# Bias terms applied by selector matmuls for a whole PSUM parity at once, with a new bank layout and re-spread input matmuls on TensorE

A Trainium2 kernel in raw Bass, reviewed for correctness before it was run.

## The reference

~~~python
import numpy as np
import jax
import jax.numpy as jnp
def _softmax(x, axis=-1):
    return jax.nn.softmax(x, axis=axis)
def _gelu(x):
    return jax.nn.gelu(x, approximate=True)
def _silu(x):
    return jax.nn.silu(x)
def _sigmoid(x):
    return jax.nn.sigmoid(x)
def _layernorm(x, axis=-1, eps=1e-05):
    m = jnp.mean(x, axis=axis, keepdims=True)
    v = jnp.var(x, axis=axis, keepdims=True)
    return (x - m) / jnp.sqrt(v + eps)
def _scatter_add(tgt, idx, src, axis=0):
    return tgt.at[idx].add(src)
def _segment_sum(src, seg, n):
    return jax.ops.segment_sum(src, seg, n)
kernel_name = 'mk_cond_resid_d2_seqx_r4_062244'
def setup_inputs(seed: int=0):
    np.random.seed(seed)
    _w = jnp.asarray
    def _rec_inputs():
        import jax
        import jax.numpy as jnp
        _rk = jax.random.key(seed)
        x = -0.000125 + 0.9999 * jax.random.normal(jax.random.fold_in(_rk, 1), (8, 512, 256), jnp.float32)
        _lenS = 512 - jax.random.randint(jax.random.fold_in(_rk, 7), (8,), 0, max(1, 512 // 4) + 1, jnp.int32)
        _lenS2 = 512 - jax.random.randint(jax.random.fold_in(_rk, 8), (8,), 0, max(1, 512 // 4) + 1, jnp.int32)
        cond_1024 = -0.00493535 + 1.00056 * jax.random.normal(jax.random.fold_in(_rk, 11), (8, 256), jnp.float32)
        return (x, cond_1024)
    x, cond_1024 = _rec_inputs()
    def _L0_cond_setup():
        import jax, jax.numpy as jnp
        import numpy as np
        import math
        D = 256
        H = 256
        key = jax.random.key(seed)
        k1, k2, k3, k4 = jax.random.split(key, 4)
        x = jax.random.normal(k1, (64, 128, D), dtype=jnp.float32)
        h0 = jax.random.normal(k2, (64, H), dtype=jnp.float32)
        Wx = jax.random.normal(k3, (D, 4 * H), dtype=jnp.float32) / math.sqrt(D)
        Wh = jax.random.normal(k4, (H, 4 * H), dtype=jnp.float32) / math.sqrt(H)
        b = jnp.zeros((4 * H,), dtype=jnp.float32)
        return {'x': x, 'h0': h0, 'Wx': Wx, 'Wh': Wh, 'b': b}
    _L0_cond_all = _L0_cond_setup()
    _L0_cond_in = {k: v for k, v in _L0_cond_all.items() if k in ('Wx', 'Wh', 'b')}
    del _L0_cond_all
    def _L1_cond_setup():
        import jax, jax.numpy as jnp
        import numpy as np
        INPUT_DIM = 256
        LATENT_DIM = 256
        key = jax.random.key(seed)
        ks = jax.random.split(key, 8)
        B, T = (64, 128)
        concat_dim = INPUT_DIM + LATENT_DIM
        s = lambda fan_in: 1.0 / np.sqrt(fan_in)
        return {'x': jax.random.normal(ks[0], (B, T, INPUT_DIM), dtype=jnp.float32), 'h0': jax.random.normal(ks[1], (B, LATENT_DIM), dtype=jnp.float32), 'w_W': jax.random.uniform(ks[2], (concat_dim, 2 * LATENT_DIM), jnp.float32, -s(concat_dim), s(concat_dim)), 'w_b': jax.random.uniform(ks[3], (2 * LATENT_DIM,), jnp.float32, -s(concat_dim), s(concat_dim)), 'wx_W': jax.random.uniform(ks[4], (INPUT_DIM, LATENT_DIM), jnp.float32, -s(INPUT_DIM), s(INPUT_DIM)), 'wx_b': jax.random.uniform(ks[5], (LATENT_DIM,), jnp.float32, -s(INPUT_DIM), s(INPUT_DIM)), 'wh_W': jax.random.uniform(ks[6], (LATENT_DIM, LATENT_DIM), jnp.float32, -s(LATENT_DIM), s(LATENT_DIM)), 'wh_b': jax.random.uniform(ks[7], (LATENT_DIM,), jnp.float32, -s(LATENT_DIM), s(LATENT_DIM))}
    _L1_cond_all = _L1_cond_setup()
    _L1_cond_in = {k: v for k, v in _L1_cond_all.items() if k in ('w_W', 'w_b', 'wx_W', 'wx_b', 'wh_W', 'wh_b')}
    del _L1_cond_all
    return {'x': x, 'cond_1024': cond_1024, 'L0_cond_Wx': _L0_cond_in['Wx'], 'L0_cond_Wh': _L0_cond_in['Wh'], 'L0_cond_b': _L0_cond_in['b'], 'L1_cond_w_W': _L1_cond_in['w_W'], 'L1_cond_w_b': _L1_cond_in['w_b'], 'L1_cond_wx_W': _L1_cond_in['wx_W'], 'L1_cond_wx_b': _L1_cond_in['wx_b'], 'L1_cond_wh_W': _L1_cond_in['wh_W'], 'L1_cond_wh_b': _L1_cond_in['wh_b']}
def reference(x, cond_1024, L0_cond_Wx, L0_cond_Wh, L0_cond_b, L1_cond_w_W, L1_cond_w_b, L1_cond_wx_W, L1_cond_wx_b, L1_cond_wh_W, L1_cond_wh_b):
    import jax
    import jax.numpy as jnp
    def _L0_cond_ref(x, h0, Wx, Wh, b):
        import jax, jax.numpy as jnp
        import numpy as np
        import math
        D = 256
        H = 256
        Hdim = h0.shape[1]
        xW = jnp.einsum('ntd,dk->ntk', x, Wx) + b
        c0 = jnp.zeros_like(h0)
        def step(carry, xw_t):
            prev_h, prev_c = carry
            a = xw_t + prev_h @ Wh
            i = jax.nn.sigmoid(a[:, :Hdim])
            f = jax.nn.sigmoid(a[:, Hdim:2 * Hdim])
            o = jax.nn.sigmoid(a[:, 2 * Hdim:3 * Hdim])
            g = jnp.tanh(a[:, 3 * Hdim:])
            next_c = f * prev_c + i * g
            next_h = o * jnp.tanh(next_c)
            return ((next_h, next_c), next_h)
        xW_t = jnp.swapaxes(xW, 0, 1)
        _, hs = jax.lax.scan(step, (h0, c0), xW_t)
        hn = jnp.swapaxes(hs, 0, 1)
        return hn
    def _L1_cond_ref(x, h0, w_W, w_b, wx_W, wx_b, wh_W, wh_b):
        import jax, jax.numpy as jnp
        import numpy as np
        INPUT_DIM = 256
        LATENT_DIM = 256
        xT = jnp.swapaxes(x, 0, 1)
        def step(h, x_t):
            fused = jax.nn.sigmoid(jnp.concatenate([x_t, h], axis=-1) @ w_W + w_b)
            hidden_state, output_state = jnp.split(fused, 2, axis=-1)
            memory_state = x_t @ wx_W + wx_b + hidden_state * (h @ wh_W + wh_b)
            h_new = output_state * h + (1.0 - output_state) * jnp.tanh(memory_state)
            return (h_new, h_new)
        _, hs = jax.lax.scan(step, h0, xT)
        return jnp.swapaxes(hs, 0, 1)
    x = x + _L0_cond_ref(x, cond_1024, L0_cond_Wx, L0_cond_Wh, L0_cond_b)
    x = x + _L1_cond_ref(x, cond_1024, L1_cond_w_W, L1_cond_w_b, L1_cond_wx_W, L1_cond_wx_b, L1_cond_wh_W, L1_cond_wh_b)
    return x
_drawn_inputs = setup_inputs
def setup_inputs(seed=0):
    import zlib
    import numpy as np
    out = dict(_drawn_inputs(seed))
    spreads = {'L0_cond_b': (0.0, 0.1)}
    factors = {'L1_cond_w_b': 8.0, 'L1_cond_wh_b': 3.902}
    for name, (base, spread) in spreads.items():
        noise = np.random.default_rng([zlib.crc32(name.encode()), seed]).standard_normal(out[name].shape)
        drawn = base * np.exp(spread * noise) if base else spread * noise
        out[name] = jnp.asarray(drawn.astype(out[name].dtype))
    for name, factor in factors.items():
        out[name] = (out[name] * factor).astype(out[name].dtype)
    return out
~~~

## The kernel before

This version passed the check below.

~~~python
import concourse.bass as bass
from concourse import mybir
from contextlib import ExitStack
def recurrent_layers(nc, x, state0, wx0, wh0, b0, wx1, wh1, b1, out):
    F32 = mybir.dt.float32
    F16 = mybir.dt.float16
    ALU = mybir.AluOpType
    ACT = mybir.ActivationFunctionType
    AX = mybir.AxisListType
    P = 128
    STEPS = 512
    B = 8
    K = 2
    S = K * B
    PART = 2
    SP = K * PART * B
    CH = 4
    CHUNK = CH * S
    BODY = 2 * CH
    LAG = BODY
    M0, M1 = 8, 6
    G, I, F, O = [6, 7], [0, 1], [2, 3], [4, 5]
    HID, OUT, CAND, MEM = [0, 1], [2, 3], [4, 5], [4, 5]
    VS = 64.0
    WS = 64.0
    ACC = VS * WS
    ctx = ExitStack()
    with ctx:
        def sb(name, shape, dt=F32):
            return ctx.enter_context(nc.sbuf_tensor(name, shape, dt))
        def sem(name):
            return ctx.enter_context(nc.semaphore(name))
        xs = sb("xs", [P, STEPS * S])
        stage = sb("stage", [P, 2 * K * (M0 + M1) * P])
        WCOLS = {"wx0": M0 * P, "wh0": M0 * P, "wx1": M1 * P, "wh1": M1 * P}
        wparts = {n: sb(n + "_parts", [P, PART, K, c], F16) for n, c in WCOLS.items()}
        NB = M0 + 8
        bias = sb("bias", [P, NB])
        bias_hi = sb("bias_hi", [P, NB], F16)
        bias_lo = sb("bias_lo", [P, NB], F16)
        bias_mv = sb("bias_mv", [P, NB, CH, PART, B], F16)
        ones = sb("ones", [P, P])
        ident = sb("ident", [P, P], F16)
        cond = sb("cond", [P, S])
        x_parts = sb("x_parts", [P, 2, CH, K, PART, B], F16)
        x1_parts = sb("x1_parts", [P, 2, CH, K, PART, B], F16)
        h0_parts = sb("h0_parts", [P, K, PART, B], F16)
        h1_parts = sb("h1_parts", [P, K, PART, B], F16)
        h0_all = sb("h0_all", [P, BODY, S])
        h1_all = sb("h1_all", [P, BODY, S])
        z_g = sb("z_g", [P, S])
        z_i = sb("z_i", [P, S])
        z_f = sb("z_f", [P, S])
        z_o = sb("z_o", [P, S])
        g_new = sb("g_new", [P, S])
        i_gate = sb("i_gate", [P, S])
        o_gate = sb("o_gate", [P, S])
        cell_pairs = [sb(f"cell_pairs{i}", [P, 2 * S + 2]) for i in range(2)]
        f_pairs = sb("f_pairs", [P, 2 * S])
        t_cell = sb("t_cell", [P, S])
        z_hid = sb("z_hid", [P, S])
        z_out = sb("z_out", [P, S])
        mem_pairs = sb("mem_pairs", [P, 2, CH, S, 2])
        hid_pairs = sb("hid_pairs", [P, 2 * S])
        mem = sb("mem", [P, 2 * S])
        u_gate = sb("u_gate", [P, S])
        keep = sb("keep", [P, S])
        fresh = sb("fresh", [P, S])
        t_mem = sb("t_mem", [P, S])
        new = sb("new", [P, S])
        def bank(name):
            return ctx.enter_context(nc.psum_tensor(name, [P, 512], F32))
        WIDTH = CH * PART * B
        b_i = [bank(f"b_i_out_mem{i}") for i in range(2)]
        b_f = [bank(f"b_f_cand{i}") for i in range(2)]
        b_go = [bank(f"b_g_o{i}") for i in range(2)]
        b_hid = [bank(f"b_hid{i}") for i in range(2)]
        def cols(banks, first, tiles):
            return [t[:, first * WIDTH:(first + tiles) * WIDTH]
                    .rearrange("p (t m q b) -> p t m q b", t=CH, m=tiles, q=PART) for t in banks]
        s_i, s_out, s_mem = cols(b_i, 0, 2), cols(b_i, 2, 2), cols(b_i, 4, 2)
        s_f, s_cand = cols(b_f, 0, 2), cols(b_f, 2, 2)
        s_g, s_o, s_hid = cols(b_go, 0, 2), cols(b_go, 2, 2), cols(b_hid, 0, 2)
        dma_x0, dma_x, dma_small = sem("dma_x0"), sem("dma_x"), sem("dma_small")
        dma_w = {n: sem("dma_" + n) for n in WCOLS}
        out_stored = sem("out_stored")
        ident_set, ident_ready = sem("ident_set"), sem("ident_ready")
        hi_ready, lo_ready = sem("hi_ready"), sem("lo_ready")
        factors_zero = sem("factors_zero")
        bias_split, bias_ready = sem("bias_split"), sem("bias_ready")
        state_hi, state_ready = sem("state_hi"), sem("state_ready")
        h0_ready, h0_whole = sem("h0_ready"), sem("h0_whole")
        g_summed, i_summed, f_summed, o_summed = sem("g_summed"), sem("i_summed"), sem("f_summed"), sem("o_summed")
        z_g_ready, z_i_ready, z_f_ready, z_o_ready = sem("z_g_ready"), sem("z_i_ready"), sem("z_f_ready"), sem("z_o_ready")
        gi_ready, cell_tanh = sem("gi_ready"), sem("cell_tanh")
        cell_terms, cell_ready = sem("cell_terms"), sem("cell_ready")
        h1_ready, h1_whole = sem("h1_ready"), sem("h1_whole")
        hid_summed, cand_summed, out_summed = sem("hid_summed"), sem("cand_summed"), sem("out_summed")
        z_hid_ready, z_out_ready = sem("z_hid_ready"), sem("z_out_ready")
        mem_terms = sem("mem_terms")
        out_gate_ready, mem_tanh = sem("out_gate_ready"), sem("mem_tanh")
        mem_ready, new_ready = sem("mem_ready"), sem("new_ready")
        x_hi, x_split, x_used = sem("x_hi"), sem("x_split"), sem("x_used")
        x1_ready, x1_hi, x1_split, x1_used = sem("x1_ready"), sem("x1_hi"), sem("x1_split"), sem("x1_used")
        mem_summed, xm_ready, out_ready = sem("mem_summed"), sem("xm_ready"), sem("out_ready")
        STAGE_AT, at = {}, 0
        for n, c in WCOLS.items():
            STAGE_AT[n] = at
            at += K * c
        def staged(n):
            return stage[:, STAGE_AT[n]:STAGE_AT[n] + K * WCOLS[n]].rearrange("p (k c) -> p k c", k=K)
        SPLITS = [("wx0", 0, 4 * K * P), ("wh0", 0, 4 * K * P), ("wx1", 0, 3 * K * P), ("wh1", 0, 3 * K * P)]
        DONE = {n: 1 + max(i for i, s in enumerate(SPLITS) if s[0] == n) for n in WCOLS}
        FIRST = 16
        block = ctx.enter_context(nc.Block())
        LOOP_FROM, LOOP_TO = 2 * BODY, STEPS - BODY
        def slots(eng, slot, twice=False):
            for t in range(LOOP_FROM):
                slot(0, 0, t)
            with eng.Fori(LOOP_FROM // BODY, LOOP_TO // BODY, 1) as turn:
                base, base_c = eng.snap(turn * BODY), eng.snap(turn * (BODY // CH))
                more = [eng.snap(turn * (2 * BODY))] if twice else []
                for t in range(BODY):
                    slot(base, base_c, t, *more)
            for t in range(LOOP_TO, STEPS + LAG + 1):
                slot(0, 0, t)
        def when(base, t):
            return None if not isinstance(base, int) else t
        def chunk_of(c0, c):
            return xs[:, bass.ds(c0 * CHUNK + c * CHUNK, CHUNK)]
        def pair(t, par, q):
            return t[:, par].rearrange("p t k q b -> p q (t k) b")[:, q]
        def odd(t):
            return t[:, :].rearrange("p (s two) -> p s two", two=2)[:, :, 1]
        def cell_of(t):
            return cell_pairs[t % 2][:, 1:1 + 2 * S].rearrange("p (s two) -> p s two", two=2)[:, :, 0]
        @block.sync
        def _(sp):
            def rows(a, lo, hi):
                return a[:, lo:hi]
            sp.dma_start(staged("wx0"), wx0).then_inc(dma_w["wx0"], 16)
            sp.dma_start(xs[:, 0:FIRST * S], rows(x, 0, FIRST * S)).then_inc(dma_x0, 16)
            sp.dma_start(staged("wh0"), wh0).then_inc(dma_w["wh0"], 16)
            sp.dma_start(staged("wx1"), wx1).then_inc(dma_w["wx1"], 16)
            sp.dma_start(staged("wh1"), wh1).then_inc(dma_w["wh1"], 16)
            sp.dma_start(xs[:, FIRST * S:], rows(x, FIRST * S, STEPS * S)).then_inc(dma_x, 16)
            W = BODY * S
            with sp.Fori(0, STEPS // BODY, 1) as n:
                sp.wait_ge(out_ready, n * 2 + 2)
                sp.dma_start(out[:, bass.ds(n * W, W)], xs[:, bass.ds(n * W, W)]).then_inc(out_stored, 16)
            sp.wait_ge(out_stored, 16 * (STEPS // BODY))
        @block.gpsimd
        def _(pool):
            pool.dma_start(cond[:, :], state0).then_inc(dma_small, 16)
            pool.dma_start(bias[:, 0:M0], b0).then_inc(dma_small, 16)
            pool.dma_start(bias[:, M0:NB], b1).then_inc(dma_small, 16)
            pool.memset(f_pairs[:, :], 0.0)
            pool.memset(hid_pairs[:, :], 0.0).then_inc(factors_zero, 1)
            pool.memset(ones[:, :], WS).then_inc(ident_set, 1)
            pool.wait_ge(ident_set, 1)
            pool.affine_select(out=ident[:, :], in_=ones[:, :], compare_op=ALU.is_equal, fill=0.0,
                               base=0, pattern=[[-1, P]], channel_multiplier=1).then_inc(ident_ready, 1)
        @block.scalar
        def _(act):
            def x_high(c, b4):
                act.activation(pair(x_parts, c % 2, 0), chunk_of(b4, c).rearrange("p (a b) -> p a b", b=B),
                               ACT.Copy, scale=VS).then_inc(x_hi, 1)
            act.wait_ge(dma_x0, 16)
            for c in range(2):
                x_high(c, 0)
            for n, lo, hi in SPLITS:
                act.wait_ge(dma_w[n], 16)
                act.activation(wparts[n][:, 0, :, lo:hi], staged(n)[:, :, lo:hi], ACT.Copy, scale=WS).then_inc(hi_ready, 1)
            act.wait_ge(factors_zero, 1)
            def tanh(out_, in_, scale=1 / ACC):
                return act.activation(out_, in_, ACT.Tanh, scale=scale)
            def sigmoid(out_, in_, scale=1 / ACC):
                return act.activation(out_, in_, ACT.Sigmoid, scale=scale)
            def slot(base, b4, t):
                n = when(base, t)
                u = t - LAG
                c, tt = t // CH, t % CH
                l0 = n is None or n < STEPS
                l1 = n is None or LAG <= n < STEPS + LAG
                if l0:
                    act.wait_ge(z_g_ready, base + t + 1)
                    tanh(g_new[:, :], z_g[:, :])
                    act.wait_ge(z_i_ready, base + t + 1)
                    sigmoid(i_gate[:, :], z_i[:, :]).then_inc(gi_ready, 1)
                    act.wait_ge(z_f_ready, base + t + 1)
                    sigmoid(odd(f_pairs), z_f[:, :]).then_inc(cell_terms, 1)
                    act.wait_ge(z_o_ready, base + t + 1)
                    sigmoid(o_gate[:, :], z_o[:, :])
                    act.wait_ge(cell_ready, base + t + 1)
                    tanh(t_cell[:, :], cell_of(t + 1), 1.0).then_inc(cell_tanh, 1)
                if l1:
                    act.wait_ge(z_hid_ready, base + u + 1)
                    sigmoid(odd(hid_pairs), z_hid[:, :]).then_inc(mem_terms, 1)
                if l1:
                    act.wait_ge(z_out_ready, base + u + 1)
                    sigmoid(u_gate[:, :], z_out[:, :]).then_inc(out_gate_ready, 1)
                    sigmoid(fresh[:, :], z_out[:, :], -1 / ACC)
                    act.wait_ge(mem_ready, base + u + 1)
                    tanh(t_mem[:, :], odd(mem)).then_inc(mem_tanh, 1)
                if tt == 1 and (n is None or c + 2 < STEPS // CH):
                    act.wait_ge(x_used, b4 + c + 1)
                    x_high(c + 2, b4)
                if tt == 0 and (n is None or 1 <= c <= STEPS // CH):
                    if n is None or c > 2:
                        act.wait_ge(x1_used, b4 + c - 2)
                    act.wait_ge(x1_ready, b4 + c)
                    act.activation(pair(x1_parts, (c - 1) % 2, 0), chunk_of(b4, c - 1).rearrange("p (a b) -> p a b", b=B),
                                   ACT.Copy, scale=VS).then_inc(x1_hi, 1)
            slots(act, slot)
        @block.vector
        def _(dve):
            V = nc.vector
            def parts(t, q):
                return t.rearrange("p k q b -> p q k b")[:, q]
            def add_parts(z, sums, done):
                V.tensor_reduce(z.rearrange("p (m b) -> p m b", b=B), sums.rearrange("p m q b -> p m b q"),
                                AX.X, ALU.add).then_inc(done, 1)
            def heads(t):
                return t.rearrange("p (k b) -> p k b", k=K)
            def pairs_of(t):
                return cell_pairs[t % 2][:, 1:1 + 2 * S].rearrange("p (s two) -> p s two", two=2)
            def steps_of(t, c):
                first = (c % 2) * CH
                return t[:, first:first + CH, :].rearrange("p t s -> p (t s)")
            dve.wait_ge(dma_small, 48)
            for pairs in cell_pairs:
                V.memset(pairs[:, :], 0.0)
            c3 = heads(cond[:, :])
            V.tensor_scalar_mul(parts(h0_parts, 0), c3, VS)
            V.tensor_scalar_mul(parts(h1_parts, 0), c3, VS)
            V.tensor_scalar_mul(h1_all[:, (LAG - 1) % BODY, :], cond[:, :], VS).then_inc(state_hi, 1)
            V.tensor_scalar_mul(bias_hi[:, :], bias[:, :], WS).then_inc(bias_split, 1)
            dve.wait_ge(state_hi, 1)
            for h in (h0_parts, h1_parts):
                V.scalar_tensor_tensor(out=parts(h, 1), in0=c3, scalar=VS, in1=parts(h, 0),
                                       op0=ALU.mult, op1=ALU.subtract).then_inc(state_ready, 1)
            dve.wait_ge(bias_split, 1)
            V.scalar_tensor_tensor(out=bias_lo[:, :], in0=bias[:, :], scalar=WS, in1=bias_hi[:, :],
                                   op0=ALU.mult, op1=ALU.subtract).then_inc(bias_split, 1)
            dve.wait_ge(bias_split, 2)
            for q, src in ((0, bias_hi), (1, bias_lo)):
                for s in range(CH):
                    ins = V.tensor_copy(bias_mv[:, :, s, q, :], src[:, :].unsqueeze(2).to_broadcast([P, NB, B]))
            ins.then_inc(bias_ready, 1)
            def low(i):
                n, lo, hi = SPLITS[i]
                dve.wait_ge(hi_ready, i + 1)
                for k in range(K):
                    ins = V.scalar_tensor_tensor(out=wparts[n][:, 1, k, lo:hi], in0=staged(n)[:, k, lo:hi], scalar=WS,
                                                 in1=wparts[n][:, 0, k, lo:hi], op0=ALU.mult, op1=ALU.subtract)
                ins.then_inc(lo_ready, 1)
            def x_low(c, b4):
                dve.wait_ge(x_hi, b4 + c + 1)
                V.scalar_tensor_tensor(out=pair(x_parts, c % 2, 1),
                                       in0=chunk_of(b4, c).rearrange("p (a b) -> p a b", b=B), scalar=VS,
                                       in1=pair(x_parts, c % 2, 0), op0=ALU.mult, op1=ALU.subtract).then_inc(x_split, 1)
            dve.wait_ge(dma_x0, 16)
            for c in range(2):
                x_low(c, 0)
            for i in range(len(SPLITS)):
                low(i)
            dve.wait_ge(dma_x, 16)
            def slot(base, b4, t, base2=0):
                n = when(base, t)
                u = t - LAG
                i0, i1 = t % BODY, (t - 1) % BODY
                c, tt = t // CH, t % CH
                l0 = n is None or n < STEPS
                l1 = n is None or LAG <= n < STEPS + LAG
                l1_before = n is None or LAG < n <= STEPS + LAG
                more_x = n is None or c + 2 < STEPS // CH
                have_x1 = n is None or 1 <= c <= STEPS // CH
                g0, g1 = c % 2, (c - LAG // CH) % 2
                if l1_before:
                    dve.wait_ge(mem_tanh, base + u)
                    V.scalar_tensor_tensor(out=new[:, :], in0=fresh[:, :], scalar=VS, in1=t_mem[:, :],
                                           op0=ALU.mult, op1=ALU.mult).then_inc(new_ready, 1)
                    dve.wait_ge(new_ready, base + u)
                    V.tensor_tensor(parts(h1_parts, 0), heads(new[:, :]), heads(keep[:, :]), ALU.add)
                    V.tensor_tensor(h1_all[:, i1, :], new[:, :], keep[:, :], ALU.add).then_inc(h1_whole, 1)
                if l0:
                    dve.wait_ge(g_summed, base + t + 1)
                    add_parts(z_g[:, :], s_g[g0][:, tt], z_g_ready)
                    dve.wait_ge(i_summed, base + t + 1)
                    add_parts(z_i[:, :], s_i[g0][:, tt], z_i_ready)
                if l1_before:
                    dve.wait_ge(h1_whole, base + u)
                    V.tensor_tensor(parts(h1_parts, 1), heads(h1_all[:, i1, :]), parts(h1_parts, 0),
                                    ALU.subtract).then_inc(h1_ready, 1)
                if l0:
                    dve.wait_ge(f_summed, base + t + 1)
                    add_parts(z_f[:, :], s_f[g0][:, tt], z_f_ready)
                here = chunk_of(b4, c - 1) if have_x1 else None
                if tt == 0 and have_x1:
                    V.tensor_tensor(here, steps_of(h0_all, c - 1), here, ALU.add).then_inc(x1_ready, 1)
                if tt == 1 and have_x1:
                    dve.wait_ge(x1_hi, b4 + c)
                    V.scalar_tensor_tensor(out=pair(x1_parts, (c - 1) % 2, 1), in0=here.rearrange("p (a b) -> p a b", b=B),
                                           scalar=VS, in1=pair(x1_parts, (c - 1) % 2, 0), op0=ALU.mult,
                                           op1=ALU.subtract).then_inc(x1_split, 1)
                if tt == 2 and more_x:
                    x_low(c + 2, b4)
                if (tt == 3 and (n is None or 3 <= c)) or (n is not None and n == STEPS + LAG):
                    result = chunk_of(b4, c - 3)
                    V.scalar_tensor_tensor(out=result, in0=steps_of(h1_all, c - 3), scalar=1 / VS, in1=result,
                                           op0=ALU.mult, op1=ALU.add).then_inc(out_ready, 1)
                if l0:
                    dve.wait_ge(o_summed, base + t + 1)
                    add_parts(z_o[:, :], s_o[g0][:, tt], z_o_ready)
                    dve.wait_ge(gi_ready, base + t + 1)
                    V.tensor_tensor(pairs_of(t)[:, :, 1], i_gate[:, :], g_new[:, :], ALU.mult).then_inc(cell_terms, 1)
                    dve.wait_ge(cell_terms, base2 + 2 * t + 2)
                    V.tensor_tensor_scan(out=cell_pairs[(t + 1) % 2][:, 0:2 * S], data0=f_pairs[:, :],
                                         data1=cell_pairs[t % 2][:, 1:1 + 2 * S], initial=0.0,
                                         op0=ALU.mult, op1=ALU.add).then_inc(cell_ready, 1)
                if l1:
                    dve.wait_ge(hid_summed, base + u + 1)
                    add_parts(z_hid[:, :], s_hid[g1][:, tt], z_hid_ready)
                    dve.wait_ge(cand_summed, base + u + 1)
                    V.tensor_reduce(mem_pairs[:, g1, tt, :, 0].rearrange("p (m b) -> p m b", b=B),
                                    s_cand[g1][:, tt].rearrange("p m q b -> p m b q"), AX.X, ALU.add).then_inc(mem_terms, 1)
                    dve.wait_ge(out_summed, base + u + 1)
                    add_parts(z_out[:, :], s_out[g1][:, tt], z_out_ready)
                if l0:
                    dve.wait_ge(cell_tanh, base + t + 1)
                    V.scalar_tensor_tensor(out=parts(h0_parts, 0), in0=heads(o_gate[:, :]), scalar=VS,
                                           in1=heads(t_cell[:, :]), op0=ALU.mult, op1=ALU.mult)
                    V.tensor_tensor(h0_all[:, i0, :], o_gate[:, :], t_cell[:, :], ALU.mult).then_inc(h0_whole, 1)
                if l1:
                    dve.wait_ge(mem_terms, base2 + 2 * u + 2)
                    V.tensor_tensor_scan(out=mem[:, :], data0=hid_pairs[:, :],
                                         data1=mem_pairs[:, g1, tt].rearrange("p s two -> p (s two)"), initial=0.0,
                                         op0=ALU.mult, op1=ALU.add).then_inc(mem_ready, 1)
                if l0:
                    dve.wait_ge(h0_whole, base + t + 1)
                    V.scalar_tensor_tensor(out=parts(h0_parts, 1), in0=heads(h0_all[:, i0, :]), scalar=VS,
                                           in1=parts(h0_parts, 0), op0=ALU.mult, op1=ALU.subtract).then_inc(h0_ready, 1)
                if l1:
                    dve.wait_ge(out_gate_ready, base + u + 1)
                    V.tensor_tensor(keep[:, :], u_gate[:, :], h1_all[:, i1, :], ALU.mult)
                if tt == 2 and have_x1:
                    dve.wait_ge(mem_summed, b4 + c)
                    V.tensor_reduce(mem_pairs[:, (c - 1) % 2, :, :, 1].rearrange("p t (m b) -> p (t m) b", b=B),
                                    s_mem[(c - 1) % 2].rearrange("p t m q b -> p (t m) b q"), AX.X, ALU.add).then_inc(xm_ready, 1)
            slots(dve, slot, twice=True)
        @block.tensor
        def _(pe):
            def mm(o, w, rhs, start=False):
                return nc.tensor.matmul(o, w, rhs, start=start, stop=True, skip_group_check=True)
            def tile(n, q, k, m):
                return wparts[n][:, q, k, m * P:(m + 1) * P]
            def first_layer(par):
                return [(s_g[par], j, "go", m, m) for j, m in enumerate(G)] + \
                       [(s_i[par], j, "i", m, m) for j, m in enumerate(I)] + \
                       [(s_f[par], j, "f", m, m) for j, m in enumerate(F)] + \
                       [(s_o[par], j, "go", m, m) for j, m in enumerate(O)]
            def second_layer(par):
                return [(s_mem[par], j, "i", m, M0 + 6 + j) for j, m in enumerate(MEM)] + \
                       [(s_hid[par], j, "hid", m, M0 + m) for j, m in enumerate(HID)] + \
                       [(s_out[par], j, "i", m, M0 + m) for j, m in enumerate(OUT)] + \
                       [(s_cand[par], j, "f", None, M0 + m) for j, m in enumerate(CAND)]
            def inputs(rows, matrix, values, begun):
                for sums, j, in_bank, m, b in rows:
                    o = sums[:, :, j].rearrange("p t q b -> p t (q b)")
                    ins = mm(o, ident[:, :], bias_mv[:, b].rearrange("p t q b -> p t (q b)"), in_bank not in begun)
                    begun.add(in_bank)
                    if m is None:
                        continue
                    for q in range(PART):
                        for k in range(K):
                            ins = mm(o, tile(matrix, q, k, m), values[:, :, k].rearrange("p t q b -> p t (q b)"))
                return ins
            def recurrent(sums, tiles, matrix, h):
                for j, m in enumerate(tiles):
                    for q in range(PART):
                        for k in range(K):
                            ins = mm(sums[:, j].rearrange("p q b -> p (q b)"), tile(matrix, q, k, m),
                                     h[:, k].rearrange("p q b -> p (q b)"))
                return ins
            pe.wait_ge(ident_ready, 1)
            pe.wait_ge(bias_ready, 1)
            pe.wait_ge(hi_ready, DONE["wx0"])
            pe.wait_ge(lo_ready, DONE["wx0"])
            pe.wait_ge(x_split, 1)
            inputs(first_layer(0), "wx0", x_parts[:, 0], set()).then_inc(x_used, 1)
            pe.wait_ge(hi_ready, len(SPLITS))
            pe.wait_ge(lo_ready, len(SPLITS))
            pe.wait_ge(state_ready, 2)
            def slot(base, b4, t):
                n = when(base, t)
                u = t - LAG
                c, tt = t // CH, t % CH
                g0, g1 = c % 2, (c - LAG // CH) % 2
                if n is None or n < STEPS:
                    if n != 0:
                        pe.wait_ge(h0_ready, base + t)
                    recurrent(s_g[g0][:, tt], G, "wh0", h0_parts).then_inc(g_summed, 1)
                    recurrent(s_i[g0][:, tt], I, "wh0", h0_parts).then_inc(i_summed, 1)
                    recurrent(s_f[g0][:, tt], F, "wh0", h0_parts).then_inc(f_summed, 1)
                    pe.wait_ge(z_g_ready, base + t + 1)
                    recurrent(s_o[g0][:, tt], O, "wh0", h0_parts).then_inc(o_summed, 1)
                if n is None or LAG <= n < STEPS + LAG:
                    if n != LAG:
                        pe.wait_ge(h1_ready, base + u)
                    recurrent(s_hid[g1][:, tt], HID, "wh1", h1_parts).then_inc(hid_summed, 1)
                    if n is None or n < STEPS:
                        pe.wait_ge(z_f_ready, base + t + 1)
                    recurrent(s_cand[g1][:, tt], CAND, "wh1", h1_parts).then_inc(cand_summed, 1)
                    recurrent(s_out[g1][:, tt], OUT, "wh1", h1_parts).then_inc(out_summed, 1)
                more = n is None or c + 1 < STEPS // CH
                other = (c + 1) % 2
                if more and tt == 0:
                    pe.wait_ge(x_split, b4 + c + 2)
                    inputs(first_layer(other)[:4], "wx0", x_parts[:, other], set())
                if more and tt == 1:
                    inputs(first_layer(other)[4:], "wx0", x_parts[:, other], {"i", "go"}).then_inc(x_used, 1)
                if n is None or 1 <= c <= STEPS // CH:
                    rows = second_layer(other)
                    begun = {"i", "f"} if more else set()
                    if tt == 2:
                        pe.wait_ge(x1_split, b4 + c)
                        inputs(rows[:2], "wx1", x1_parts[:, other], begun).then_inc(mem_summed, 1)
                        inputs(rows[2:4], "wx1", x1_parts[:, other], begun)
                    if tt == 3:
                        pe.wait_ge(xm_ready, b4 + c)
                        inputs(rows[4:], "wx1", x1_parts[:, other], begun | {"i"}).then_inc(x1_used, 1)
            slots(pe, slot)
def kernel(x, cond_1024, L0_cond_Wx, L0_cond_Wh, L0_cond_b, L1_cond_w_W, L1_cond_w_b,
           L1_cond_wx_W, L1_cond_wx_b, L1_cond_wh_W, L1_cond_wh_b):
    import numpy as np
    import concourse.bacc as bacc
    from concourse import mybir as _mybir
    from concourse.bass_utils import run_bass_kernel_spmd
    n, steps, d = x.shape
    p, k = 128, d // 128
    def matrix(w):
        w = np.asarray(w)
        return np.ascontiguousarray(w.reshape(k, p, -1).transpose(1, 0, 2))
    def column(b):
        return np.asarray(b).reshape(-1, p).T
    w_W = np.asarray(L1_cond_w_W)
    arrays = {
        "x": np.ascontiguousarray(np.asarray(x).reshape(n, steps, k, p).transpose(3, 1, 2, 0)).reshape(p, -1),
        "state0": np.ascontiguousarray(np.asarray(cond_1024).reshape(n, k, p).transpose(2, 1, 0)).reshape(p, -1),
        "wx0": matrix(L0_cond_Wx), "wh0": matrix(L0_cond_Wh),
        "b0": np.ascontiguousarray(column(L0_cond_b)),
        "wx1": matrix(np.concatenate([w_W[:d], np.asarray(L1_cond_wx_W)], axis=1)),
        "wh1": matrix(np.concatenate([w_W[d:], np.asarray(L1_cond_wh_W)], axis=1)),
        "b1": np.ascontiguousarray(np.concatenate(
            [column(L1_cond_w_b), column(L1_cond_wh_b), column(L1_cond_wx_b)], axis=1)),
    }
    nc = bacc.Bacc("TRN2", target_bir_lowering=False, num_devices=1)
    args = [nc.dram_tensor(name, a.shape, _mybir.dt.float32, kind="ExternalInput").ap() for name, a in arrays.items()]
    out = nc.dram_tensor("out", [p, steps * k * n], _mybir.dt.float32, kind="ExternalOutput").ap()
    recurrent_layers(nc, *args, out)
    r = run_bass_kernel_spmd(nc, [arrays], core_ids=[0])
    got = np.asarray(r.results[0]["out"]).reshape(p, steps, k, n)
    return np.ascontiguousarray(got.transpose(3, 1, 2, 0)).reshape(n, steps, d)
~~~

## The change

The identity-matrix bias matmuls, one per output tile, are replaced by eight matmuls per chunk. Bias rows in fp16 high and low halves are multiplied by a 0/1 selector, which seeds the q = 0 accumulation columns of every tile of one PSUM parity. Output-gate sums get their own bank and hidden-gate sums share the g bank, so the output-gate matmuls no longer wait for `z_g_ready`. The input products are cut into smaller runs placed before and after the second layer's recurrent matmuls, to fill TensorE's waiting time.

~~~diff
--- before.py
+++ after.py
@@ -1,8 +1,8 @@
 import concourse.bass as bass
 from concourse import mybir
 from contextlib import ExitStack
-def recurrent_layers(nc, x, state0, wx0, wh0, b0, wx1, wh1, b1, out):
+def recurrent_layers(nc, x, state0, wx0, wh0, wx1, wh1, biases, out):
     F32 = mybir.dt.float32
     F16 = mybir.dt.float16
     ALU = mybir.AluOpType
     ACT = mybir.ActivationFunctionType
@@ -33,15 +33,13 @@
         xs = sb("xs", [P, STEPS * S])
         stage = sb("stage", [P, 2 * K * (M0 + M1) * P])
         WCOLS = {"wx0": M0 * P, "wh0": M0 * P, "wx1": M1 * P, "wh1": M1 * P}
         wparts = {n: sb(n + "_parts", [P, PART, K, c], F16) for n, c in WCOLS.items()}
-        NB = M0 + 8
-        bias = sb("bias", [P, NB])
-        bias_hi = sb("bias_hi", [P, NB], F16)
-        bias_lo = sb("bias_lo", [P, NB], F16)
-        bias_mv = sb("bias_mv", [P, NB, CH, PART, B], F16)
-        ones = sb("ones", [P, P])
-        ident = sb("ident", [P, P], F16)
+        NB, LOW = M0 + M1 + K, 32
+        bias = sb("bias", [2 * LOW, P])
+        bias_rows = sb("bias_rows", [2 * LOW, P], F16)
+        ones = sb("ones", [2 * LOW, NB, CH, B], F16)
+        chosen = sb("chosen", [2 * LOW, NB, CH, B], F16)
         cond = sb("cond", [P, S])
         x_parts = sb("x_parts", [P, 2, CH, K, PART, B], F16)
         x1_parts = sb("x1_parts", [P, 2, CH, K, PART, B], F16)
         h0_parts = sb("h0_parts", [P, K, PART, B], F16)
@@ -72,20 +70,22 @@
             return ctx.enter_context(nc.psum_tensor(name, [P, 512], F32))
         WIDTH = CH * PART * B
         b_i = [bank(f"b_i_out_mem{i}") for i in range(2)]
         b_f = [bank(f"b_f_cand{i}") for i in range(2)]
-        b_go = [bank(f"b_g_o{i}") for i in range(2)]
-        b_hid = [bank(f"b_hid{i}") for i in range(2)]
+        b_g = [bank(f"b_g_hid{i}") for i in range(2)]
+        b_o = [bank(f"b_o{i}") for i in range(2)]
+        BANKS = [(b_i, 3 * K), (b_f, 2 * K), (b_g, 2 * K), (b_o, K)]
         def cols(banks, first, tiles):
             return [t[:, first * WIDTH:(first + tiles) * WIDTH]
                     .rearrange("p (t m q b) -> p t m q b", t=CH, m=tiles, q=PART) for t in banks]
-        s_i, s_out, s_mem = cols(b_i, 0, 2), cols(b_i, 2, 2), cols(b_i, 4, 2)
-        s_f, s_cand = cols(b_f, 0, 2), cols(b_f, 2, 2)
-        s_g, s_o, s_hid = cols(b_go, 0, 2), cols(b_go, 2, 2), cols(b_hid, 0, 2)
+        s_i, s_out, s_mem = cols(b_i, 0, K), cols(b_i, K, K), cols(b_i, 2 * K, K)
+        s_f, s_cand = cols(b_f, 0, K), cols(b_f, K, K)
+        s_g, s_hid = cols(b_g, 0, K), cols(b_g, K, K)
+        s_o = cols(b_o, 0, K)
         dma_x0, dma_x, dma_small = sem("dma_x0"), sem("dma_x"), sem("dma_small")
         dma_w = {n: sem("dma_" + n) for n in WCOLS}
         out_stored = sem("out_stored")
-        ident_set, ident_ready = sem("ident_set"), sem("ident_ready")
+        rows_zero, ones_set, chosen_ready = sem("rows_zero"), sem("ones_set"), sem("chosen_ready")
         hi_ready, lo_ready = sem("hi_ready"), sem("lo_ready")
         factors_zero = sem("factors_zero")
         bias_split, bias_ready = sem("bias_split"), sem("bias_ready")
         state_hi, state_ready = sem("state_hi"), sem("state_ready")
@@ -151,16 +151,18 @@
             sp.wait_ge(out_stored, 16 * (STEPS // BODY))
         @block.gpsimd
         def _(pool):
             pool.dma_start(cond[:, :], state0).then_inc(dma_small, 16)
-            pool.dma_start(bias[:, 0:M0], b0).then_inc(dma_small, 16)
-            pool.dma_start(bias[:, M0:NB], b1).then_inc(dma_small, 16)
+            for at in (0, LOW):
+                pool.dma_start(bias[at:at + NB, :], biases).then_inc(dma_small, 16)
+            pool.memset(bias_rows[:, :], 0.0).then_inc(rows_zero, 1)
             pool.memset(f_pairs[:, :], 0.0)
             pool.memset(hid_pairs[:, :], 0.0).then_inc(factors_zero, 1)
-            pool.memset(ones[:, :], WS).then_inc(ident_set, 1)
-            pool.wait_ge(ident_set, 1)
-            pool.affine_select(out=ident[:, :], in_=ones[:, :], compare_op=ALU.is_equal, fill=0.0,
-                               base=0, pattern=[[-1, P]], channel_multiplier=1).then_inc(ident_ready, 1)
+            pool.memset(ones[:, :, :, :], 1.0).then_inc(ones_set, 1)
+            pool.wait_ge(ones_set, 1)
+            for at in (0, LOW):
+                pool.affine_select(out=chosen[at:at + LOW], in_=ones[at:at + LOW], compare_op=ALU.is_equal, fill=0.0,
+                                   base=0, pattern=[[-1, NB], [0, CH], [0, B]], channel_multiplier=1).then_inc(chosen_ready, 1)
         @block.scalar
         def _(act):
             def x_high(c, b4):
                 act.activation(pair(x_parts, c % 2, 0), chunk_of(b4, c).rearrange("p (a b) -> p a b", b=B),
@@ -233,21 +235,18 @@
             c3 = heads(cond[:, :])
             V.tensor_scalar_mul(parts(h0_parts, 0), c3, VS)
             V.tensor_scalar_mul(parts(h1_parts, 0), c3, VS)
             V.tensor_scalar_mul(h1_all[:, (LAG - 1) % BODY, :], cond[:, :], VS).then_inc(state_hi, 1)
-            V.tensor_scalar_mul(bias_hi[:, :], bias[:, :], WS).then_inc(bias_split, 1)
+            dve.wait_ge(rows_zero, 1)
+            V.tensor_scalar_mul(bias_rows[0:NB, :], bias[0:NB, :], WS)
+            V.tensor_scalar_mul(bias_rows[LOW:LOW + NB, :], bias[LOW:LOW + NB, :], WS).then_inc(bias_split, 1)
             dve.wait_ge(state_hi, 1)
             for h in (h0_parts, h1_parts):
                 V.scalar_tensor_tensor(out=parts(h, 1), in0=c3, scalar=VS, in1=parts(h, 0),
                                        op0=ALU.mult, op1=ALU.subtract).then_inc(state_ready, 1)
             dve.wait_ge(bias_split, 1)
-            V.scalar_tensor_tensor(out=bias_lo[:, :], in0=bias[:, :], scalar=WS, in1=bias_hi[:, :],
-                                   op0=ALU.mult, op1=ALU.subtract).then_inc(bias_split, 1)
-            dve.wait_ge(bias_split, 2)
-            for q, src in ((0, bias_hi), (1, bias_lo)):
-                for s in range(CH):
-                    ins = V.tensor_copy(bias_mv[:, :, s, q, :], src[:, :].unsqueeze(2).to_broadcast([P, NB, B]))
-            ins.then_inc(bias_ready, 1)
+            V.scalar_tensor_tensor(out=bias_rows[LOW:LOW + NB, :], in0=bias[LOW:LOW + NB, :], scalar=WS,
+                                   in1=bias_rows[LOW:LOW + NB, :], op0=ALU.mult, op1=ALU.subtract).then_inc(bias_ready, 1)
             def low(i):
                 n, lo, hi = SPLITS[i]
                 dve.wait_ge(hi_ready, i + 1)
                 for k in range(K):
@@ -353,83 +352,99 @@
             def mm(o, w, rhs, start=False):
                 return nc.tensor.matmul(o, w, rhs, start=start, stop=True, skip_group_check=True)
             def tile(n, q, k, m):
                 return wparts[n][:, q, k, m * P:(m + 1) * P]
+            def biases_in(par):
+                row = 0
+                for banks, tiles in BANKS:
+                    for first in range(0, tiles, K):
+                        o = banks[par][:, first * WIDTH:(first + K) * WIDTH] \
+                            .rearrange("p (t m q b) -> p m t q b", t=CH, m=K, q=PART)[:, :, :, 0]
+                        mm(o, bias_rows[:, :], chosen[:, row:row + K], first == 0)
+                        row += K
             def first_layer(par):
-                return [(s_g[par], j, "go", m, m) for j, m in enumerate(G)] + \
-                       [(s_i[par], j, "i", m, m) for j, m in enumerate(I)] + \
-                       [(s_f[par], j, "f", m, m) for j, m in enumerate(F)] + \
-                       [(s_o[par], j, "go", m, m) for j, m in enumerate(O)]
+                return [(s[par], j, m) for s, ms in ((s_g, G), (s_i, I), (s_f, F), (s_o, O)) for j, m in enumerate(ms)]
             def second_layer(par):
-                return [(s_mem[par], j, "i", m, M0 + 6 + j) for j, m in enumerate(MEM)] + \
-                       [(s_hid[par], j, "hid", m, M0 + m) for j, m in enumerate(HID)] + \
-                       [(s_out[par], j, "i", m, M0 + m) for j, m in enumerate(OUT)] + \
-                       [(s_cand[par], j, "f", None, M0 + m) for j, m in enumerate(CAND)]
-            def inputs(rows, matrix, values, begun):
-                for sums, j, in_bank, m, b in rows:
-                    o = sums[:, :, j].rearrange("p t q b -> p t (q b)")
-                    ins = mm(o, ident[:, :], bias_mv[:, b].rearrange("p t q b -> p t (q b)"), in_bank not in begun)
-                    begun.add(in_bank)
-                    if m is None:
-                        continue
-                    for q in range(PART):
-                        for k in range(K):
-                            ins = mm(o, tile(matrix, q, k, m), values[:, :, k].rearrange("p t q b -> p t (q b)"))
+                return [(s[par], j, m) for s, ms in ((s_mem, MEM), (s_hid, HID), (s_out, OUT)) for j, m in enumerate(ms)]
+            PER = PART * K
+            def inputs(rows, matrix, values, lo, hi):
+                for n in range(lo, hi):
+                    sums, j, m = rows[n // PER]
+                    q, k = n % PER // K, n % K
+                    ins = mm(sums[:, :, j].rearrange("p t q b -> p t (q b)"), tile(matrix, q, k, m),
+                             values[:, :, k].rearrange("p t q b -> p t (q b)"))
                 return ins
             def recurrent(sums, tiles, matrix, h):
                 for j, m in enumerate(tiles):
                     for q in range(PART):
                         for k in range(K):
                             ins = mm(sums[:, j].rearrange("p q b -> p (q b)"), tile(matrix, q, k, m),
                                      h[:, k].rearrange("p q b -> p (q b)"))
                 return ins
-            pe.wait_ge(ident_ready, 1)
+            pe.wait_ge(chosen_ready, 2)
             pe.wait_ge(bias_ready, 1)
+            biases_in(0)
             pe.wait_ge(hi_ready, DONE["wx0"])
             pe.wait_ge(lo_ready, DONE["wx0"])
             pe.wait_ge(x_split, 1)
-            inputs(first_layer(0), "wx0", x_parts[:, 0], set()).then_inc(x_used, 1)
+            inputs(first_layer(0), "wx0", x_parts[:, 0], 0, M0 * PER).then_inc(x_used, 1)
             pe.wait_ge(hi_ready, len(SPLITS))
             pe.wait_ge(lo_ready, len(SPLITS))
             pe.wait_ge(state_ready, 2)
             def slot(base, b4, t):
                 n = when(base, t)
                 u = t - LAG
                 c, tt = t // CH, t % CH
                 g0, g1 = c % 2, (c - LAG // CH) % 2
+                other = (c + 1) % 2
+                more = n is None or c + 1 < STEPS // CH
+                have_x1 = n is None or 1 <= c <= STEPS // CH
+                SHARE = (M0 + M1) * PER // CH
+                EARLY = 3
+                def x_products(lo, hi):
+                    return inputs(first_layer(other), "wx0", x_parts[:, other], lo, hi)
+                def x1_products(lo, hi):
+                    return inputs(second_layer(other), "wx1", x1_parts[:, other], lo, hi)
                 if n is None or n < STEPS:
                     if n != 0:
                         pe.wait_ge(h0_ready, base + t)
                     recurrent(s_g[g0][:, tt], G, "wh0", h0_parts).then_inc(g_summed, 1)
                     recurrent(s_i[g0][:, tt], I, "wh0", h0_parts).then_inc(i_summed, 1)
                     recurrent(s_f[g0][:, tt], F, "wh0", h0_parts).then_inc(f_summed, 1)
-                    pe.wait_ge(z_g_ready, base + t + 1)
                     recurrent(s_o[g0][:, tt], O, "wh0", h0_parts).then_inc(o_summed, 1)
+                if tt == 0 and more:
+                    pe.wait_ge(x_split, b4 + c + 2)
+                    biases_in(other)
+                elif tt == 0 and have_x1:
+                    biases_in(other)
+                if tt == 1 and more:
+                    x_products(SHARE - 4, SHARE - 1)
+                if tt == 2 and more:
+                    x_products(M0 * PER - 4, M0 * PER).then_inc(x_used, 1)
+                if tt == 3 and have_x1:
+                    x1_products(2 * PER + 2, 2 * PER + 4)
                 if n is None or LAG <= n < STEPS + LAG:
                     if n != LAG:
                         pe.wait_ge(h1_ready, base + u)
+                    else:
+                        pe.wait_ge(z_g_ready, base + t + 1)
                     recurrent(s_hid[g1][:, tt], HID, "wh1", h1_parts).then_inc(hid_summed, 1)
                     if n is None or n < STEPS:
                         pe.wait_ge(z_f_ready, base + t + 1)
                     recurrent(s_cand[g1][:, tt], CAND, "wh1", h1_parts).then_inc(cand_summed, 1)
                     recurrent(s_out[g1][:, tt], OUT, "wh1", h1_parts).then_inc(out_summed, 1)
-                more = n is None or c + 1 < STEPS // CH
-                other = (c + 1) % 2
-                if more and tt == 0:
-                    pe.wait_ge(x_split, b4 + c + 2)
-                    inputs(first_layer(other)[:4], "wx0", x_parts[:, other], set())
-                if more and tt == 1:
-                    inputs(first_layer(other)[4:], "wx0", x_parts[:, other], {"i", "go"}).then_inc(x_used, 1)
-                if n is None or 1 <= c <= STEPS // CH:
-                    rows = second_layer(other)
-                    begun = {"i", "f"} if more else set()
-                    if tt == 2:
-                        pe.wait_ge(x1_split, b4 + c)
-                        inputs(rows[:2], "wx1", x1_parts[:, other], begun).then_inc(mem_summed, 1)
-                        inputs(rows[2:4], "wx1", x1_parts[:, other], begun)
-                    if tt == 3:
-                        pe.wait_ge(xm_ready, b4 + c)
-                        inputs(rows[4:], "wx1", x1_parts[:, other], begun | {"i"}).then_inc(x1_used, 1)
+                if tt == 0 and more:
+                    x_products(0, SHARE - 4)
+                if tt == 1 and more:
+                    x_products(SHARE - 1, M0 * PER - 4)
+                if tt == 2 and have_x1:
+                    pe.wait_ge(x1_split, b4 + c)
+                    x1_products(0, 2 * PER).then_inc(mem_summed, 1)
+                    x1_products(2 * PER, 2 * PER + 2)
+                if tt == 3 and have_x1:
+                    x1_products(2 * PER + 4, 4 * PER)
+                    pe.wait_ge(xm_ready, b4 + c)
+                    x1_products(4 * PER, M1 * PER).then_inc(x1_used, 1)
             slots(pe, slot)
 def kernel(x, cond_1024, L0_cond_Wx, L0_cond_Wh, L0_cond_b, L1_cond_w_W, L1_cond_w_b,
            L1_cond_wx_W, L1_cond_wx_b, L1_cond_wh_W, L1_cond_wh_b):
     import numpy as np
@@ -440,20 +455,19 @@
     p, k = 128, d // 128
     def matrix(w):
         w = np.asarray(w)
         return np.ascontiguousarray(w.reshape(k, p, -1).transpose(1, 0, 2))
-    def column(b):
-        return np.asarray(b).reshape(-1, p).T
+    cut = np.asarray
+    b0, b_w = cut(L0_cond_b), cut(L1_cond_w_b)
     w_W = np.asarray(L1_cond_w_W)
     arrays = {
         "x": np.ascontiguousarray(np.asarray(x).reshape(n, steps, k, p).transpose(3, 1, 2, 0)).reshape(p, -1),
         "state0": np.ascontiguousarray(np.asarray(cond_1024).reshape(n, k, p).transpose(2, 1, 0)).reshape(p, -1),
         "wx0": matrix(L0_cond_Wx), "wh0": matrix(L0_cond_Wh),
-        "b0": np.ascontiguousarray(column(L0_cond_b)),
         "wx1": matrix(np.concatenate([w_W[:d], np.asarray(L1_cond_wx_W)], axis=1)),
         "wh1": matrix(np.concatenate([w_W[d:], np.asarray(L1_cond_wh_W)], axis=1)),
-        "b1": np.ascontiguousarray(np.concatenate(
-            [column(L1_cond_w_b), column(L1_cond_wh_b), column(L1_cond_wx_b)], axis=1)),
+        "biases": np.concatenate([cut(v).reshape(-1, p) for v in (
+            b0[0:d], b_w[d:], L1_cond_wx_b, b0[d:2 * d], L1_cond_wh_b, b0[3 * d:], b_w[:d], b0[2 * d:3 * d])]),
     }
     nc = bacc.Bacc("TRN2", target_bir_lowering=False, num_devices=1)
     args = [nc.dram_tensor(name, a.shape, _mybir.dt.float32, kind="ExternalInput").ap() for name, a in arrays.items()]
     out = nc.dram_tensor("out", [p, steps * k * n], _mybir.dt.float32, kind="ExternalOutput").ap()
~~~

## The check

The check is the build for the chip, then a run in the instruction-level simulator with its race detector on. The run must end, and the outputs must be finite and agree with the reference within bounds. The ways it can end:

A. it passes
B. a data race: two accesses to the same memory (SBUF, PSUM or DRAM) that nothing orders, a PSUM bank conflict among them
C. a semaphore race: a wait that different increments can meet, or an increment or clear that is not ordered with a wait and can change what the wait sees
D. deadlock or hang: instructions wait on each other for ever, whether the build finds the cycle, the simulator stops, or the run times out
E. NaN or inf turns up in an output or on the way
F. wrong values: finite, but they differ from the reference by more than the check allows
G. a read of memory that was never written or still holds another tile's data, or an access out of bounds
H. the build refuses the kernel: no space, an operand or instruction that the hardware rules do not allow, or a check of the builder such as low-precision accumulation
I. the chip stops the program with an error

## The review, before the run

**PSUM reuse by `biases_in(other)`.** At `tt == 0` of chunk c, eight matmuls write all four banks of parity (c+1)%2, four of them with `start`. DVE last read those banks in slot 4c-1, through `add_parts` on `s_o`, `s_hid` and `s_out` and the `s_cand` reduce.

- For 1 ≤ c ≤ 127, `pe.wait_ge(h0_ready, base + t)` comes first. DVE increments `h0_ready` in slot t-1 after the `z_out` reduce, so the reads are finished. This covers every loop trip and c = 127 (t = 508).
- For c = 128, t = 512, `n < STEPS` is false, so there is no `h0_ready` wait. `more` is false, so there is no `x_split` wait. `elif tt == 0 and have_x1: biases_in(other)` runs with other = 1, ahead of `pe.wait_ge(h1_ready, base + u)`.

The waits TensorE has passed by then are `h0_ready` ≥ 511, `h1_ready` ≥ 503, `z_f_ready` ≥ 512 and `xm_ready` ≥ 127. The latest of these DVE events is the `z_f` reduce of slot 511, since `xm_ready` 127 belongs to slot 510. DVE's later reads in slot 511, of `s_o[1][:, 3]`, `s_hid[1][:, 3]`, `s_cand[1][:, 3]` and `s_out[1][:, 3]`, are unordered with the bias writes to the same q = 0 columns. After the `s_out` recurrent, only twelve short matmuls come before those writes. The old kernel opened these banks at `tt == 2`, behind several `h1_ready` waits. This place deserves the least trust.

**Bias scale.** Inputs and recurrent products carry VS·WS = 4096, and ACT divides by `ACC`. The old bias was 64 (`ident`) times 64·bias. The new one is `bias_rows` = 64·bias times `chosen` = 1.0, from `pool.memset(ones[:, :, :, :], 1.0)`. The host does not scale `biases`, so every bias acts at 1/64 strength. With `L0_cond_b` spread 0.1 and `L1_cond_w_b` up to about 0.35, the outputs would be plainly wrong. That appears only in the final comparison.

**Written bits.** `biases_in` fills only q = 0. The Trainium skill's PSUM page says a `first_mm` matmul clears the bits of the whole bank and a later matmul without it overwrites where the bit is clear. The q = 1 columns are therefore set by the first product, and `s_cand` by its recurrent matmuls. Safe.

**Bank sharing within a parity.**
- `s_hid` with `s_g`: `h1_ready` of the same slot follows the `z_g` reduce, and n == LAG uses `z_g_ready`. Safe.
- `s_cand` with `s_f`: the `z_f_ready` wait is kept. Safe.
- `s_out` with `s_i`: `h1_ready` follows the `z_i` reduce. Safe.
- `s_mem` read against `s_out` products: the `xm_ready` wait is kept, and only `s_hid` products run in between. Safe.
- `s_o` is alone, so removing its `z_g_ready` wait is sound.

**Counts.**
- The x ranges 0–10, 10–13, 13–28, 28–32 cover all 32 products. The x1 ranges 0–8, 8–10, 10–12, 12–16, 16–24 cover all 24.
- `x_used` is c+1 after chunk c-1, matching ACT's wait of c+1. `x1_used` is c-2 after chunk c-2, as needed.
- `dma_small` reaches 16 + 2·16 = 48. `chosen_ready` reaches 2.
- No wait cycle was found. `xm_ready` and `x1_split` are each produced before the slot that needs them, and `mem_summed` in the slot that needs it.

**Setup and layout.**
- DVE waits for `rows_zero` before writing `bias_rows`. The in-place low split waits for `bias_split`, and both its inputs start at partition 32.
- Rows 16–31 and 48–63 are zeroed. `bias` is read only where DMA wrote it.
- NB = 16 matches the eight pairs of host rows, whose order matches `BANKS`: i, out, mem, f, cand, g, hid, o.
- Output `[128, 2, 4, 8]` matches the selector slice; the largest bank uses 384 of 512 columns.

Two faults stand. The unordered PSUM access is met while the simulator runs; the bias scale is met only when results are compared.

Chances: A 2%, B 62%, C 1%, D 1%, E 1%, F 29%, G 1%, H 2%, I 1%.
Forecast: B

## The result

The version failed with a data race.

~~~text
PsumBankConflict: PSUM bank conflict (core 0): DVE READ(b_f_cand1) and the earlier PE WRITE(b_f_cand1) both use PSUM bank 3, partitions 0-31, and nothing orders them: the earlier instruction is PE instruction #36661 and engine DVE is only synchronized with PE instructions through #36636. Two engines may not access one 2048-byte PSUM bank within the same 32-partition quadrant at the same time, reads included and whether or not their bytes overlap (here partitions 0-127 on PE and 0-127 on DVE): the bank is one single-ported RAM per partition and the hardware does not arbitrate. On trn2 the NEFF runs to completion and NRT reports TRAINIUM_NC_ERROR_TYPE_PSUM_COLLISION (NRT_EXEC_COMPLETED_WITH_ERR, code 1004), a colliding read can return corrupted data and a colliding Activation or DVE write is mostly dropped; measured for every pairing of a PE write, an Activation read or write and a DVE read or write in one block, clean across quadrants and across banks. Order the two with a semaphore wait, or put them on different banks. (neuron-cc's scheduler fences such pairs, in a pass concourse does not run; Tile serializes the accesses to each PSUM bank.)
Prior Instruction I-4313 :  PE Matmult out=[dt.float32@b_f_cand1_set+128:[[512, 128], [16, 2], [32, 4], [1, 8]]] in=[dt.float16@chosen_set+256:[[512, 64], [1, 64]], dt.float16@bias_rows_set:[[128, 64], [1, 128]]] start_tensor_calc=False stop_tensor_calc=True tile_size=(64, 128) tile_position=(0, 0) 
Current Instruction I-1891 : DVE TensorReduce wait:S[cand_summed]>=504 out=[dt.float32@mem_pairs_set+224:[[256, 128], [2, 16]]] in=[dt.float32@b_f_cand1_set+224:[[512, 128], [16, 2], [1, 8], [8, 2]]] op=AluOpType.add axis=AxisListType.X  update:S[mem_terms]++1
~~~

## The repair

A later version passed the same check. Against the failing version:

~~~diff
--- before.py
+++ after.py
@@ -37,7 +37,7 @@
         NB, LOW = M0 + M1 + K, 32
         bias = sb("bias", [2 * LOW, P])
         bias_rows = sb("bias_rows", [2 * LOW, P], F16)
-        ones = sb("ones", [2 * LOW, NB, CH, B], F16)
+        full = sb("full", [2 * LOW, NB, CH, B], F16)
         chosen = sb("chosen", [2 * LOW, NB, CH, B], F16)
         cond = sb("cond", [P, S])
         x_parts = sb("x_parts", [P, 2, CH, K, PART, B], F16)
@@ -84,7 +84,7 @@
         dma_x0, dma_x, dma_small = sem("dma_x0"), sem("dma_x"), sem("dma_small")
         dma_w = {n: sem("dma_" + n) for n in WCOLS}
         out_stored = sem("out_stored")
-        rows_zero, ones_set, chosen_ready = sem("rows_zero"), sem("ones_set"), sem("chosen_ready")
+        rows_zero, full_set, chosen_ready = sem("rows_zero"), sem("full_set"), sem("chosen_ready")
         hi_ready, lo_ready = sem("hi_ready"), sem("lo_ready")
         factors_zero = sem("factors_zero")
         bias_split, bias_ready = sem("bias_split"), sem("bias_ready")
@@ -157,10 +157,10 @@
             pool.memset(bias_rows[:, :], 0.0).then_inc(rows_zero, 1)
             pool.memset(f_pairs[:, :], 0.0)
             pool.memset(hid_pairs[:, :], 0.0).then_inc(factors_zero, 1)
-            pool.memset(ones[:, :, :, :], 1.0).then_inc(ones_set, 1)
-            pool.wait_ge(ones_set, 1)
+            pool.memset(full[:, :, :, :], VS).then_inc(full_set, 1)
+            pool.wait_ge(full_set, 1)
             for at in (0, LOW):
-                pool.affine_select(out=chosen[at:at + LOW], in_=ones[at:at + LOW], compare_op=ALU.is_equal, fill=0.0,
+                pool.affine_select(out=chosen[at:at + LOW], in_=full[at:at + LOW], compare_op=ALU.is_equal, fill=0.0,
                                    base=0, pattern=[[-1, NB], [0, CH], [0, B]], channel_multiplier=1).then_inc(chosen_ready, 1)
         @block.scalar
         def _(act):
@@ -414,8 +414,6 @@
                 if tt == 0 and more:
                     pe.wait_ge(x_split, b4 + c + 2)
                     biases_in(other)
-                elif tt == 0 and have_x1:
-                    biases_in(other)
                 if tt == 1 and more:
                     x_products(SHARE - 4, SHARE - 1)
                 if tt == 2 and more:
@@ -434,6 +432,8 @@
                     recurrent(s_out[g1][:, tt], OUT, "wh1", h1_parts).then_inc(out_summed, 1)
                 if tt == 0 and more:
                     x_products(0, SHARE - 4)
+                elif tt == 0 and have_x1:
+                    biases_in(other)
                 if tt == 1 and more:
                     x_products(SHARE - 1, M0 * PER - 4)
                 if tt == 2 and have_x1:
~~~

## Which parts matter

Each of these was run through the same check:

- only the part of the repair at lines 417 to 418 (from `elif tt == 0 and have_x1:`) of the failing version: gave wrong values ("output 0 (8, 512, 256): relative error 8.238e-02 (under 2e-2 is asked for); farthest at (5, 508, 91): 1.0452518463134766 for 0.008049041032791138")
- only the part of the repair at lines 437 to 437 (from `if tt == 1 and more:`) of the failing version: failed with a data race, as before
- the repair without its part at lines 417 to 418 (from `elif tt == 0 and have_x1:`) of the failing version: failed with a data race, as before
- the repair without its part at lines 437 to 437 (from `if tt == 1 and more:`) of the failing version: gave wrong values ("output 0 (8, 512, 256): relative error 3.092e-02 (under 2e-2 is asked for); farthest at (0, 508, 125): 1.119184970855713 for -0.00212937593460083")

## Why

The race comes from the branch `elif tt == 0 and have_x1:` with `biases_in(other)`. It runs before the second layer's `pe.wait_ge(h1_ready, base + u)`.

**The reader.** The message names a DVE reduce that waits for `cand_summed` >= 504. In the tail slots base is 0 and the wait is `base + u + 1`, so u = 503 and t = 511. The offsets agree. The output `mem_pairs_set+224` is parity 1 (128) plus tt = 3 (96). The input `b_f_cand1_set+224` is the cand area (128) plus tt = 3 (96).

**The writer.** Its output starts at `b_f_cand1_set+128`, the cand area. Its selector starts at `chosen_set+256`, which is row 8 at 32 elements a row: the second pair of rows of `b_f`. This is the fifth matmul of `biases_in`. At t = 512, c = 128 and other = 1, so it writes this bank.

**The gap.** DVE is synchronized through PE #36636 and the writer is #36661, 25 later. From the last cand matmul of slot 511 PE issues 8 matmuls for `s_out`, 4 + 8 input products, then 5 bias matmuls: 25. DVE's `cand_summed` wait therefore covers PE up to the cand sums only.

**No order the other way.** At t = 512 `n < STEPS` is false, so there is no `h0_ready` wait. `more` is false, so there is no `x_split` wait. The latest DVE event PE has waited for is `z_f_ready` 512. DVE's reads of `s_o`, `s_hid`, `s_cand` and `s_out` in slot 511 come after it. In earlier chunks `h0_ready` follows all four reads of the slot before, so the same call is safe there.

The harm goes beyond bank sharing. The first `b_f` bias matmul carries `start`, which clears the bank's written-bits. The cand bias matmul then overwrites the q = 0 half of sums that DVE still needs.

**The repair.** Removing lines 417–418 takes the writes away from the unordered place. Run alone, that ended the race but gave wrong values (8.238e-02), farthest at step 508. The branch also served c = 127, so the second layer's last two chunks (steps 504 to 511) then get no bias matmul and no clearing matmul, and by the code their products add to old sums.

The branch inserted before line 437 does the work again after the recurrent matmuls of slots 508 and 512. In slot 512 that is behind `h1_ready` 504, which DVE increments in slot 512, after every read of slot 511. This is real ordering, not a silenced check. The insertion alone still raced, because the early call remained. The repair without it gave 3.092e-02, again farthest at step 508. Both order parts are needed.

**The other part.** The change of the selector from 1.0 to `VS` has nothing to do with the race. The repair without lines 417–418 contains it and still raced; lines 417–418 alone lack it and did not race. It mends a second fault. Products carry VS·WS = 4096 but bias carried only WS = 64, so bias acted at 1/64 strength. The two wrong-value runs differ only in this part, 8.238e-02 against 3.092e-02. The name `full` for `ones` has no effect of its own.

**Not settled.** Both order parts without the scale part: not run. The larger error makes a wrong-values failure likely there. The tool reported one pair only; conflicts on the `s_o`, `s_hid` and `s_out` reads follow from the code, but no message shows them.

## On a chip

Yes, it could do harm: the Trainium skill's PSUM page says that two engines on one bank and quadrant at once raise `PSUM_COLLISION` (status 1004) and that colliding reads return wrong data. Even without a collision in the same cycle, the code lets PE overwrite cand sums that DVE has yet to read. Whether the timing meets on a given chip run is not shown.

## The review in hindsight

The review was right, down to the place. The deciding step was to follow `biases_in(other)` past the loop to c = 128 and see which waits drop out: "For c = 128, t = 512, `n < STEPS` is false, so there is no `h0_ready` wait." It then listed the values PE had passed, found the `z_f` reduce of slot 511 as the latest, and named `s_cand[1][:, 3]` among the reads left unordered. That is the read in the message.

It also found the 1/64 bias scale, which the repair mends, and ranked the race first because the race is met while the simulator runs and values are compared only at the end.

One detail is inexact. "The old kernel opened these banks at `tt == 2`" holds for `b_i` and `b_hid`. For c = 128 the old `b_f`, the bank in the message, was opened at `tt == 3` with `rows[4:]`, and `b_go` was not opened at all. The argument does not depend on this.

## What to carry to other kernels

When a write into a shared PSUM bank moves earlier, list for every trip the wait that orders it after the bank's last read. Do the last trips separately, since guards such as `n < STEPS` remove waits there. A wait on one reduce does not cover reads that the same engine makes later in that slot. Once a race is found, still check the arithmetic: here a scale fault lay behind it, and mending the order alone need not have been enough.
